# A change to a kernel

A Trainium2 kernel in raw Bass. Each change is traced through the code before it is run; then its result is given, and at the end why.

## The inputs

From the reference program:

~~~python
kernel_name = 'mk_lm_tower_d1_tok_ids768_r4_17db94'
~~~

The reference program's inputs, by name, type and shape:

~~~text
x: int32 [16, 512]
L0_tok_wte: float32 [50257, 192]
L0_tok_W_proj: float32 [512, 192]
L0_tok_ln_w: float32 [192]
L0_tok_ln_b: float32 [192]
L0_tok_W_val: float32 [512, 192]
L0_tok_W_out: float32 [192, 512]
L0_tok_trace0: float32 [8, 64, 64]
L0_attn_w_qkv: float32 [192, 576]
L0_attn_w_out: float32 [192, 192]
L0_ffn_w_fc: float32 [768, 192]
L0_ffn_b_fc: float32 [768]
L0_ffn_w_proj: float32 [192, 768]
L0_ffn_b_proj: float32 [192]
L0_ffn_alpha_e: float32 [3]
L0_ffn_alpha_r: float32 [3]
~~~

## The kernel

This version passes the check below. Parts that the changes do not touch are left out, as marked.

~~~python
from contextlib import ExitStack
import numpy as np
import concourse.bass as bass
from concourse import mybir
F32 = mybir.dt.float32
BF16 = mybir.dt.bfloat16
F32R = mybir.dt.float32r
I32 = mybir.dt.int32
ACT = mybir.ActivationFunctionType
ALU = mybir.AluOpType
AX_X = mybir.AxisListType.X
P = 128
B, S, D = 16, 512, 192
C = D // 2
CH = 8
TS = S // CH
# ... lines 17 to 20 left out
NH, HD = 12, 16
NT = S // P
# ... lines 23 to 25 left out
UPDATE = 0.1 / (B * (S - LAG))
SCALE = float(D) ** -0.5
EMBED = [96, 144, 192]
RATIO = [2, 3, 4]
QPARTS = [0, 0, 1, 0, 1, 2]
KPARTS = [0, 1, 0, 2, 1, 0]
ST = 6 * HD
MAXIMA = NH * NT
STEPS = 24
LATE_MAX_AT = 5
H0_AT = (0, 1)
# ... lines 37 to 44 stand in the diff
VALUES_AT = (6, 10, 13, 19, 22)
LAST_VALUES_AT = 2
MAX_AT = [(1, 0, 0, 0, 1), (1, 0, 0, 2, 0), (0, 0, 0, 0, 1), (2, 0, 0, 0, 1),
          (0, 0, 0, 0, 0), (0, 0, 0, 0, 1), (1, 2, 0, 0, 0), (2, 0, 0, 0, 0),
          (0, 0, 0, 1, 0), (0, 0, 0, 0, 0), (1, 1, 2, 1, 0), (1, 0, 0, 0, 1),
          (0, 0, 0, 1, 0), (2, 2, 0, 0, 2), (1, 0, 0, 0, 0), (1, 0, 0, 0, 0),
          (1, 0, 0, 2, 1), (1, 0, 0, 0, 0), (2, 0, 0, 0, 1), (0, 0, 2, 0, 1),
          (1, 0, 0, 0, 0), (0, 0, 0, 0, 2), (0, 0, 1, 0, 0), (1, 0, 0, 0, 0)]
assert sum(sum(counts) for counts in MAX_AT) == MAXIMA
LOTS = [(0, 8), (8, NH)]
KEY_HEADS = [(0, 4), (4, NH)]
# ... lines 56 to 64 left out
RSQRT_SEED = 0x5F3759DF
NEWTON = 3
RSQRT_STEPS = 1 + 3 * NEWTON
def wait(eng, sem, value):
    if not (isinstance(value, int) and value <= 0):
        eng.wait_ge(sem, value)
def wait_apart(eng, sem, value, passed):
    wait(eng, sem, value)
    if not isinstance(value, int):
        eng.sem_inc(passed, 1)
def tower(nc, ids, wte, wpT, wvT, wpN, woT, t0T, lnw, lnb, wqk, wout, w0T, bfc, w1T, bproj,
# ... lines 76 to 81 stand in the diff
    with ExitStack() as top:
        places = {}
        def sb(name, shape, dt, ctx=top):
            places[name] = -(-nc.sbuf_base // 32) * 32
            return ctx.enter_context(nc.sbuf_tensor(name, shape, dt))
        def sem(name):
            return top.enter_context(nc.semaphore(name))
        ps = top.enter_context(nc.psum_tensor("ps", [P, 8, 512], F32))
        ident = sb("ident", [P, P], F32)
        M_c = sb("M_c", [P, 4, D], F32R)
        w0 = sb("w0", [C, 2, HID], F32)
# ... lines 93 to 100 left out
        lnxf = sb("lnxf", [P, 2, S], F32)
# ... lines 102 to 112 left out
        wide = sb("wide", [P, 2 * B * S], F32)
        passed = sem("passed")
# ... lines 115 to 133 left out
        def mix_start(dve):
            dve.wait_ge(d_al, 32)
            for i in range(3):
                step(dve, dve.tensor_scalar(a[:, 3 * i:3 * i + 3], ar[:, :], ae[:, i:i + 1], None, ALU.mult))
            dve.wait_ge(g_mask, 12)
            step(dve, dve.tensor_scalar(ema[:, :], a[0:C, :], em[:, 0:1], None, ALU.mult))
            for ij in range(9):
                step(dve, dve.tensor_scalar(hma[:, ij, :], hm[:, ij, :], a[:, ij:ij + 1], None, ALU.mult))
# ... lines 142 to 152 left out
        def mix_end(dve):
            dve.wait_ge(d_ffn, 16 * 4)
            dve.tensor_tensor(w0[:, :, :], w0[:, :, :], c0[:, :, :], ALU.mult)
            dve.tensor_tensor(w1[:, :, :], w1[:, :, :], c1[:, :, :], ALU.mult)
            dve.tensor_tensor(b0[:, :], b0[:, :], c0b[:, :], ALU.mult)
            step(dve, dve.tensor_tensor(b1[:, :], b1[:, :], c1b[:, :], ALU.mult))
        with ExitStack() as ph:
# ... lines 160 to 213 left out
            def token_sync(sp):
                sp.dma_start(idx[:, :], ids).then_inc(d_idx, 16)
                for to, of in ((lw[:, :], lnw), (lb[:, :], lnb), (wp[0:C, :, :], wpT), (wv[:, :, :], wvT),
                               (wpn[:, :, :], wpN), (wo[:, :, :], woT), (t0[:, :, :], t0T), (wqk_s[:, :, :], wqk),
                               (wout_s[:, :, :], wout)):
                    sp.dma_start(to, of).then_inc(d_const, 16)
                for to, of in ((w0[:, :, :], w0T), (w1[:, :, :], w1T), (b0[:, :], bfc),
                               (b1[:, :], bproj.to_broadcast([P, D]))):
                    sp.dma_start(to, of).then_inc(d_ffn, 16)
                sp.dma_start(ae[:, :], al_e.to_broadcast([P, 3])).then_inc(d_al, 16)
                sp.dma_start(ar[:, :], al_r.to_broadcast([P, 3])).then_inc(d_al, 16)
# ... lines 225 to 230 left out
            def load_here(sp, n):
                for to, at, c, frm, rows in LNX_PIECES:
                    sp.dma_start(lnxf[at:at + rows, to, 1:S], lnx[frm:frm + rows, c, n * S:(n + 1) * S - 1]).then_inc(d_x, 16)
            def store_lnx(sp, batches):
                for b in batches:
                    sp.dma_start(lnx_d[b, :, :].rearrange("(c p) t -> p c t", c=2), lnx[:, :, b * S:(b + 1) * S]).then_inc(d_lnx[b // 4], 16)
# ... lines 237 to 264 left out
            def token_scalar(act):
# ... lines 266 to 275 left out
                for i in range(2):
                    act.copy(G[0:C + i, i, :], G_ps[i]).then_inc(c_m, 1)
                act.wait_ge(t_m, 2)
                for i in range(2):
                    act.copy(U[:, i, :], ps[0:C, i, :]).then_inc(c_m, 1)
                act.wait_ge(t_m, 4)
                act.copy(X[:, :, :], X_ps).then_inc(c_m, 1)
            def token_vector(dve):
# ... lines 284 to 294 left out
                for c in range(2):
                    dve.tensor_scalar(wp[0:C, c, :], wp[0:C, c, :], lw[:, c:c + 1], None, ALU.mult).then_inc(v_wp, 1)
                dve.tensor_copy(wp[C:C + 1, 1, :], ps[C:C + 1, 6, :]).then_inc(v_wp, 1)
                dve.tensor_scalar(t0[:, :, :], t0[:, :, :], DECAY, None, ALU.mult).then_inc(v_wp, 1)
                dve.wait_ge(t_bw, 2)
                for c in range(2):
                    dve.tensor_tensor(wqk_s[:, c, :], wqk_s[:, c, :], ps[0:C, 7, 0:2 * D], ALU.subtract).then_inc(v_wp, 1)
# ... lines 302 to 304 left out
                for c in range(2):
                    dve.tensor_tensor(wout_c[:, 2 * c + 1, :], wout_s[:, c, :], wout_c[:, 2 * c, :].bitcast(F32),
                                      ALU.subtract).then_inc(v_wo, 1)
# ... lines 308 to 311 left out
                def variances(r, k):
                    wait_apart(dve, v_st, 8 * r + 8, passed)
                    wait_apart(dve, v_xn, 8 * (r - 1), passed)
# ... lines 315 to 318 left out
                def deviations(r, k):
                    y = rstd[k]
                    dve.wait_ge(v_var, r + 1)
                    dve.tensor_scalar(y[:, :].bitcast(I32), ve[k][:, :].bitcast(I32), -0.5, float(RSQRT_SEED),
                                      ALU.mult, ALU.add).then_inc(v_rs, 1)
                    for i in range(NEWTON):
                        dve.wait_ge(v_rs, RSQRT_STEPS * r + 3 * i + 1)
                        dve.tensor_tensor(newt[:, :], y[:, :], y[:, :], ALU.mult).then_inc(v_rs, 1)
                        dve.wait_ge(v_rs, RSQRT_STEPS * r + 3 * i + 2)
                        dve.scalar_tensor_tensor(out=newt[:, :], in0=newt[:, :], scalar=-0.5, in1=ve[k][:, :],
                                                 op0=ALU.mult, op1=ALU.mult).then_inc(v_rs, 1)
                        dve.wait_ge(v_rs, RSQRT_STEPS * r + 3 * i + 3)
                        dve.scalar_tensor_tensor(out=y[:, :], in0=newt[:, :], scalar=1.5, in1=y[:, :],
                                                 op0=ALU.add, op1=ALU.mult).then_inc(v_rs, 1)
                def normalise(r, k):
                    wait_apart(dve, v_rs, RSQRT_STEPS * (r + 1), passed)
                    for i in range(2):
                        dve.wait_ge(t_G, 2 * r + i + 1)
                        for j in range(4):
                            m = 4 * i + j
                            dve.tensor_scalar(xn[:, i, j, 0:D], tile_of(8 * r + m), mv[k][:, m, 0:1],
                                              rstd[k][:, m:m + 1], ALU.subtract, ALU.mult).then_inc(v_xn, 1)
# ... lines 341 to 360 left out
                dve.tensor_scalar(tok[:, TS:TS + LAG, :], tok[:, TS:TS + LAG, :], keep[:, 0:1], None,
                                  ALU.mult).then_inc(v_ag, 4)
# ... lines 363 to 367 left out
                dve.scalar_tensor_tensor(out=trace[:, :, :], in0=trace_ps, scalar=UPDATE, in1=t0[:, :, :],
                                         op0=ALU.mult, op1=ALU.add).then_inc(c_m, 1)
# ... lines 370 to 442 left out
        ve2 = sb("ve2", [P, NT], F32)
        rstd2 = sb("rstd2", [P, NT], F32)
        lx = zc0 = sb("lx_or_zc0", [P, 3, S], F32R)
        x_room, rest_room = sb("x", [P, 3 * S], F32), sb("rest", [P, 3 * S], F32)
        x = x_room[:, :].rearrange("p (c n) -> p c n", c=3)
        rest = rest_room[:, :].rearrange("p (c n) -> p c n", c=3)
        part = [sb(f"part{r}", [P, 3, S], BF16) for r in range(3)]
        atc = sb("atc", [P, 4, S], F32R)
        kaug = [sb(f"kaug{k}", [P, NT, NH, 2 * HD], F32) for k in range(2)]
        mx = sb("mx", [P, NT, NH], F32)
# ... lines 453 to 460 stand in the diff
        E = wide[:, 0:16 * S].rearrange("p (u j i n) -> p u j i n", u=2, j=4, i=2)
        odd = wide[:, 16 * S:16 * S + NH * S].bitcast(BF16).rearrange("p (a h n) -> p a h n", a=2, h=NH)
        qs = [q_even[:, :, :], odd[:, 0, :, :]]
        ks = [k_even[:, :, :], odd[:, 1, :, :]]
        ROWS = ST + 2
        g_ones = sem("g_ones")
        d_h0 = sem("d_h0")
        d_pt = [sem(f"d_pt{r}") for r in range(3)]
        d_st = [sem(f"d_st{g}") for g in range(3)]
        d_m = [sem(f"d_m{k}") for k in range(2)]
# ... lines 471 to 473 left out
        a_lh, l_ll = sem("a_lh"), sem("l_ll")
        d_rs, d_rb = sem("d_rs"), sem("d_rb")
        t_pr, v_x = sem("t_pr"), sem("v_x")
        a_hi = sem("a_hi")
        v_first, d_first = sem("v_first"), sem("d_first")
        p_rest, p_mid, p_lo = sem("p_rest"), sem("p_mid"), sem("p_lo")
        t_kt, a_kt = sem("t_kt"), sem("a_kt")
        t_mx, v_mx = sem("t_mx"), sem("v_mx")
        t_mt = sem("t_mt")
        v_mh, v_mp, a_m = sem("v_mh"), sem("v_mp"), sem("a_m")
# ... lines 484 to 490 stand in the diff
        def tiles(room, k):
            return room[:, k * NT * D:(k + 1) * NT * D].rearrange("p (t e) -> p t e", t=NT)
        hin, yin = [tiles(rest_room, 0), tiles(wide, 0)], [tiles(rest_room, 1), tiles(wide, 1)]
        hs, fz = [tiles(x_room, 0), tiles(wide, 20)], tiles(x_room, 1)
        hb = [tiles(wide, 2 + k) for k in range(2)]
        res = [h0, y]
        act_s = [wide[:, (4 + 4 * k) * NT * D:(4 + 4 * k) * NT * D + HC * S].rearrange("p (m n) -> p m n", m=HC)
                 for k in range(2)]
        def over(name, shape, dt, at):
            return nc.alloc_sbuf_tensor_at(name, shape, dt, offset=at)
        zc = [zc0, over("zc1", [P, 3, S], F32R, places["part0"])]
        act_hi = [over("act_hi0", [P, HC, S], F32R, places["kaug0"]),
                  over("act_hi1", [P, HC, S], F32R, places["wide"] + 12 * NT * D * 4)]
        act_lo = [over("act_lo0", [P, HC, S], F32R, places["kaug0"] + HC * S * 4),
                  over("act_lo1", [P, HC, S], F32R, places["wide"] + 16 * NT * D * 4)]
# ... lines 506 to 523 left out
        def load_sums(sp, n, k):
            wait(sp, f_h, n - 1)
            for to, of in ((hin[k], h0_d), (yin[k], y_d)):
                sp.dma_start(to.rearrange("p t e -> p (t e)"),
                             of[bass.ds(n, 1), :, :].rearrange("o p m -> (o p) m")).then_inc(f_ld[k], 16)
# ... lines 529 to 537 left out
        def ffn_variances(dve, n):
            wait_apart(dve, f_st, NT * n + NT, passed)
# ... lines 540 to 546 left out
        def ffn_normalise(dve, n, k):
            dve.wait_ge(f_rstd, n + 1)
            wait(dve, f_zt, 2 * n)
            for t in range(NT):
                dve.tensor_scalar(fz[:, t, :], hs[k][:, t, :], mv3[:, t, 0:1], rstd3[:, t:t + 1],
                                  ALU.subtract, ALU.mult).then_inc(f_z, 1)
# ... lines 553 to 560 left out
        def ffn_high(act, n, k, c):
# ... lines 562 to 565 left out
            act.copy(zc[k][0:width, c, :], ps[0:width, 4 + c, :]).then_inc(f_zh, 1)
        def ffn_low(dve, n, k):
            for c, (at, to, rows) in enumerate(LOW_PLACES):
                dve.wait_ge(f_zh, 2 * n + c + 1)
                dve.tensor_tensor(zc[k][at:at + rows, to, :], ps[0:rows, 4 + c, :], zc[k][0:rows, c, :].bitcast(F32),
                                  ALU.subtract).then_inc(f_zl, 1)
        def load_rows(eng, par, g, part_no, which):
            parts, stack = ((QPARTS, qs[par]), (KPARTS, ks[par]))[which]
            for r in range(6):
                if parts[r] == part_no:
                    rows = parts_d[part_no, which * D + 64 * g:which * D + 64 * (g + 1), :]
                    eng.dma_start(stack[HD * r:HD * (r + 1), 4 * g:4 * g + 4, :],
                                  rows.rearrange("(h d) t -> d h t", d=HD)).then_inc(d_st[g], 16)
        def attention_sync(sp):
            def load_x(n):
                wait_apart(sp, l_ll, 2 * n, passed)
                rows = lnx_d[bass.ds(n, 1), :, 0:S - 1].rearrange("o d t -> (o d) t")
                sp.dma_start(lnxf[:, 0, 1:S], rows[0:P, :]).then_inc(d_x, 16)
                for half_at in (0, P // 2):
                    sp.dma_start(lnxf[half_at:half_at + P // 2, 1, 1:S], rows[P:D, :]).then_inc(d_x, 16)
            def store_rstd(n):
                wait_apart(sp, p_r2, 2 * n + 2, passed)
                sp.dma_start(rstd_d.rearrange("o (t p) -> p (o t)", p=P), rstd2[:, :],
                             allow_slow_non_contiguous=True).then_inc(d_rs, 16)
            def load_rstd(n):
                wait_apart(sp, v_x, 3 * n, passed)
                wait_apart(sp, d_rs, 16 * n + 16, passed)
                sp.dma_start(rstd_b[:, :], rstd_d.to_broadcast([P, S])).then_inc(d_rb, 16)
            def store_h0(n):
                wait_apart(sp, a_h0, 2 * n + 2, passed)
                sp.dma_start(h0_d[bass.ds(n, 1), :, :].rearrange("o p m -> (o p) m"),
                             h0[:, :, :].rearrange("p t e -> p (t e)")).then_inc(d_h0, 16)
            def store_part(n, r):
                for g in range(3):
                    wait_apart(sp, d_st[g], 192 * n, passed)
                sp.wait_ge((a_hi, p_mid, p_lo)[r], 3 * (n + 1))
                sp.dma_start(parts_d[r, :, :].rearrange("(c p) t -> p c t", p=P),
                             part[r][:, :, :]).then_inc(d_pt[r], 16)
            def load_stacks(n, par, g, part_no):
                wait_apart(sp, d_pt[part_no], 16 * n + 16, passed)
                wait(sp, t_qk, STEPS * (n - 2) + 8 * (g + 1))
                for which in range(2):
                    load_rows(sp, par, g, part_no, which)
            def load_max(n, par, lot):
                lo, hi = LOTS[lot]
                wait_apart(sp, a_m, 2 * n + lot + 1, passed)
                wait(sp, t_qk, STEPS * (n - 1))
# ... lines 613 to 653 stand in the diff
                    for r in (1, 2):
                        store_part(b + 2, r)
                    for r in (1, 2):
# ... lines 657 to 663 stand in the diff
                    for r in range(3):
                        load_stacks(b + 2, par, 1, r)
            store_h0(0)
            sp.wait_ge(l_ll, 2)
            load_here(sp, 1)
            store_rstd(0)
            load_rstd(0)
            sp.wait_ge(a_hi, 2)
            for c in range(2):
                sp.dma_start(parts_d[0, c * P:(c + 1) * P, :], part[0][:, c, :]).then_inc(d_first, 16)
            sp.wait_ge(v_first, 3)
# ... lines 675 to 687 left out
            load_x(2)
# ... lines 689 to 703 left out
                load_stacks(1, 1, 1, r)
            sequence(0, 0, first=True)
            sequence(1, 1)
            with sp.Fori(1, B // 2 - 2) as it:
                sequence(2 * it, 0)
                sequence(2 * it + 1, 1)
            sequence(B - 4, 0)
            sequence(B - 3, 1, ahead=False)
            sequence(B - 2, 0, ahead=False, front=False)
            sp.wait_ge(p_lo, 3 * B)
            sp.wait_ge(d_h0, 16)
# ... lines 715 to 726 stand in the diff
            sp.wait_ge(a_y, 2 * B)
            sp.dma_start(y_d[B - 1, :, :], y[:, :, :].rearrange("p t e -> p (t e)")).then_inc(d_y, 16)
            sp.wait_ge(d_y, 16 * B)
        def attention_gpsimd(pool):
            def lnx_low(n):
                pool.wait_ge(a_lh, 2 * n + 1)
                pool.tensor_tensor(lx[:, 2, :], lnxf[:, 0, :], lx[:, 0, :].bitcast(F32), ALU.subtract).then_inc(l_ll, 1)
                wait_apart(pool, l_ll, 2 * n + 1, passed)
                pool.wait_ge(a_lh, 2 * n + 2)
                pool.tensor_tensor(lx[P // 2:P, 1, :], lnxf[P // 2:P, 1, :], lx[P // 2:P, 1, :].bitcast(F32),
                                   ALU.subtract).then_inc(l_ll, 1)
                wait_apart(pool, l_ll, 2 * n + 2, passed)
            def low(n, c):
                pool.wait_ge(a_ah, 2 * n + c + 1)
                pool.tensor_tensor(atc[:, 2 * c + 1, :], (o_pair, o_one)[c][:, :], atc[:, 2 * c, :].bitcast(F32),
                                   ALU.subtract).then_inc(p_al, 1)
            def norm(n):
                for i in range(2):
                    if i == 0:
                        wait_apart(pool, d_rs, 16 * n, passed)
# ... lines 747 to 749 left out
            def split(n):
                for c in range(3):
                    pool.wait_ge(a_hi, 3 * n + c + 1)
                    wait(pool, p_lo, 3 * n)
                    pool.tensor_tensor(rest[:, c, :], x[:, c, :], part[0][:, c, :], ALU.subtract).then_inc(p_rest, 1)
                    wait_apart(pool, p_rest, 3 * n + c + 1, passed)
                    wait_apart(pool, d_pt[1], 16 * n, passed)
                    pool.tensor_copy(part[1][:, c, :], rest[:, c, :]).then_inc(p_mid, 1)
                for c in range(3):
                    pool.wait_ge(p_mid, 3 * n + c + 1)
                    wait(pool, d_pt[2], 16 * n)
                    pool.tensor_tensor(part[2][:, c, :], rest[:, c, :], part[1][:, c, :], ALU.subtract).then_inc(p_lo, 1)
            lnx_low(0)
            norm(0)
            pool.wait_ge(p_r2, 2)
            pool.wait_ge(t_m, 7)
            pool.memset(ks[0][ST:ROWS, :, :], 1.0).then_inc(g_ones, 1)
            pool.wait_ge(g_ones, 1)
            for i, c in enumerate((0, 2)):
                pool.wait_ge(a_hi, c + 1)
                pool.tensor_tensor(rest[:, c, :], x[:, c, :], part[0][:, c, :], ALU.subtract).then_inc(p_rest, 1 + i)
                pool.wait_ge(p_rest, 1 + 2 * i)
# ... lines 772 to 782 stand in the diff
            for k in range(4):
# ... lines 784 to 790 stand in the diff
            with pool.Fori(3, B) as n:
                lnx_low(n)
                norm(n)
                for c in range(2):
                    low(n - 3, c)
                split(n)
            for n in (B - 3, B - 2):
                for c in range(2):
                    low(n, c)
            pool.wait_ge(v_mix, MIX_STEPS)
            pool.tensor_copy(w0_hi[:, :, :], w0[:, :, :]).then_inc(p_w0, 1)
            pool.wait_ge(p_w0, 1)
            pool.tensor_tensor(w0_lo[:, :, :], w0[:, :, :], w0_hi[:, :, :].bitcast(F32),
                               ALU.subtract).then_inc(p_w0, 1)
            pool.wait_ge(p_w0, 2)
            pool.wait_ge(t_qk, STEPS * (B - 1))
            pool.memset(w0c[P // 2:P, 3, :].bitcast(F32), 0.0).then_inc(p_w0c, 1)
            pool.wait_ge(p_w0c, 1)
            pool.tensor_copy(w1c[:, :, 0, :], w1[:, :, :]).then_inc(p_w1c, 1)
            pool.wait_ge(p_w1c, 1)
# ... lines 811 to 821 stand in the diff
                if i == 0:
                    wait(act, v_s2, NT * n)
                    wait(act, d_h0, 16 * n)
                act.copy(h0[:, 2 * i:2 * i + 2, :],
                         ps[:, bank, 0:2 * D].rearrange("p (t e) -> p t e", t=2)).then_inc(a_h0, 1)
            def lnx_high(n, c):
                act.wait_ge(d_x, 64 * (n + 1) if isinstance(n, int) and n < 2 else 48 * n + 32)
                wait(act, t_pr, 3 * n)
                act.copy(lx[:, c, :], lnxf[:, c, :]).then_inc(a_lh, 1)
            def high(n, c):
                act.wait_ge(v_x, 3 * n + c + 1)
                if c == 0:
                    wait(act, d_pt[0], 16 * n)
                act.copy(part[0][:, c, :], x[:, c, :]).then_inc(a_hi, 1)
            def k_copy(n, par, c):
# ... lines 837 to 839 left out
                act.copy(kaug[par][:, :, lo:hi, 0:HD],
                         mb[:, :].rearrange("p (t h d) -> p t h d", t=NT, h=8)[:, :, 8 - (hi - lo):8, :]).then_inc(a_kt, 1)
            def m_copy(n, lot):
                act.wait_ge(t_mt, 2 * n + lot + 1)
                wait(act, d_m[lot], 32 * n)
                act.copy(mrow[lot][:, :], mb[0:2 * (LOTS[lot][1] - LOTS[lot][0]), :]).then_inc(a_m, 1)
            def y_copy(n, i):
                act.wait_ge(t_op, 2 * n + i + 1)
                wait(act, d_y, 16 * n)
                act.copy(y[:, 2 * i:2 * i + 2, :],
                         mb[:, 0:2 * D].rearrange("p (t e) -> p t e", t=2)).then_inc(a_y, 1)
            def exp(b, s):
                u = s // 4
                act.wait_ge(t_qk, STEPS * b + s + 1)
                if s % 4 == 0:
                    wait(act, t_pv, 6 * b + u - 1)
                act.activation(E[:, u % 2, s % 4, :, :], ps[:, 2 * (s % 2):2 * (s % 2) + 2, :], ACT.Exp,
                               scale=SCALE).then_inc(a_exp, 1)
            def o_copy(n, g):
                act.wait_ge(t_pv, 6 * n + 2 * g + 2)
                if g == 0:
                    wait(act, p_al, 2 * n - 1)
# ... lines 862 to 868 stand in the diff
                if c == 0:
                    wait(act, t_op, 2 * n)
                act.copy(atc[:, 2 * c, :], (o_pair, o_one)[c][:, :]).then_inc(a_ah, 1)
            def sequence(b, par, first=False, front=True, last=False, ahead=True):
                for s in range(STEPS):
                    exp(b, s)
                    if s in (VALUES_AT[1], VALUES_AT[3]):
                        o_copy(b, s // 8 - 1)
                    if s == LATE_MAX_AT:
                        m_copy(b, 1)
                    if s == LAST_VALUES_AT and not first:
                        o_copy(b - 1, 2)
                    if s in H0_AT and front:
# ... lines 882 to 884 left out
                    if s in PROJECT_AT and front:
                        high(b + 2, PROJECT_AT.index(s))
                    if s in HIGH_AT and front and ahead:
                        lnx_high(b + 3, HIGH_AT.index(s))
                    if s in SPLIT_AT and not first:
                        a_high(b - 1, SPLIT_AT.index(s))
                    if s in OUT_AT and not first:
# ... lines 892 to 897 left out
            act.copy(M_c[:, :, :].rearrange("p (c r) e -> p c r e", r=2)[:, :, 0, :], M_ps).then_inc(c_m, 1)
            act.wait_ge(t_m, 6)
            act.copy(MT, MT_ps).then_inc(c_m, 1)
# ... lines 901 to 903 left out
            act.copy(wqk_c[:, :, :].rearrange("p (c r) e -> p c r e", r=2)[:, :, 0, :], N_ps).then_inc(c_m, 1)
# ... lines 905 to 918 left out
                lnx_high(2, c)
            m_copy(0, 0)
            for k in range(4):
                act.wait_ge(d_lnx[k], 64)
            sequence(0, 0, first=True)
            sequence(1, 1)
            with act.Fori(1, B // 2 - 2) as it:
                sequence(2 * it, 0)
                sequence(2 * it + 1, 1)
            sequence(B - 4, 0)
            sequence(B - 3, 1, ahead=False)
# ... lines 930 to 942 stand in the diff
                act.wait_ge(d_y, 16 * (B - 1))
                act.copy(y[:, 2 * i:2 * i + 2, :], ps[:, 7 - i, 0:2 * D].rearrange("p (t e) -> p t e", t=2)).then_inc(a_y, 1)
        def attention_vector(dve):
            def norm(n, i):
                dve.wait_ge(a_h0, 2 * n + i + 1)
                for t in (2 * i, 2 * i + 1):
                    dve.bn_stats(st2[:, t, :], h0[:, t, :]).then_inc(v_s2, 1)
                wait_apart(dve, v_s2, NT * n + 2 * i + 2, passed)
                for t in (2 * i, 2 * i + 1):
                    dve.bn_aggr(mv2[:, t, :], st2[:, t, :]).then_inc(v_a2, 1)
# ... lines 953 to 955 left out
            def lnx_low(n):
                dve.wait_ge(a_lh, 2 * n + 2)
                dve.tensor_tensor(lx[:, 2, :], lnxf[:, 0, :], lx[:, 0, :].bitcast(F32), ALU.subtract).then_inc(l_ll, 1)
                dve.tensor_tensor(lx[P // 2:P, 1, :], lnxf[P // 2:P, 1, :], lx[P // 2:P, 1, :].bitcast(F32),
                                  ALU.subtract).then_inc(l_ll, 1)
            def scale(n, c, bank=7):
# ... lines 962 to 966 left out
                dve.tensor_tensor(x[:, c, :], ps[:, bank, :], rstd_b[:, :], ALU.mult).then_inc(v_x, 1)
            def maxima(n, k):
                dve.wait_ge(t_mx, MAXIMA * n + k + 1)
                dve.tensor_reduce(mx[:, k % NT, k // NT:k // NT + 1], ps[:, 4 + k % 2, :], AX_X,
                                  ALU.max, negate=True).then_inc(v_mx, 1)
            def split_max(n, lot):
                lo, hi = LOTS[lot]
                dve.wait_ge(v_mx, MAXIMA * n + NT * hi)
                wait(dve, t_mt, 2 * (n - 1) + lot + 1)
                dve.tensor_copy(mhi[lot][:, :, :], mx[:, :, lo:hi]).then_inc(v_mh, 1)
                dve.wait_ge(v_mh, 2 * n + lot + 1)
# ... lines 978 to 992 stand in the diff
                    counts = MAX_AT[s]
                    for place in range(5):
                        if place == 0 and s == SPLIT_MAX_AT and not last:
                            split_max(b + 1, 0)
                        if place == 3 and s == H0_AT[1] and front:
                            norm(b + 2, 0)
                        if place == 4:
                            if s == H0_AT[1] + 1 and front:
# ... lines 1001 to 1006 stand in the diff
                                mix(dve, 4 + MIX_AT.index(s))
                                if s == MIX_AT[-1]:
                                    mix_end(dve)
                        if not last:
                            for _ in range(counts[place]):
                                maxima(b + 1, k)
                                k += 1
                if not last:
                    split_max(b + 1, 1)
            dve.wait_ge(c_m, 7)
            for c, rows in enumerate((P, P // 2)):
                dve.tensor_tensor(M_c[0:rows, 2 * c + 1, :], M_ps[0:rows, c, :],
                                  M_c[0:rows, 2 * c, :].bitcast(F32), ALU.subtract).then_inc(v_mw, 1)
# ... lines 1020 to 1022 left out
            for c, rows in enumerate((P, P // 2)):
                dve.tensor_tensor(wqk_c[0:rows, 2 * c + 1, :], N_ps[0:rows, c, :],
                                  wqk_c[0:rows, 2 * c, :].bitcast(F32), ALU.subtract).then_inc(v_mw, 1)
# ... lines 1026 to 1028 left out
            dve.tensor_tensor(rest[:, 1, :], x[:, 1, :], part[0][:, 1, :], ALU.subtract).then_inc(v_first, 1)
# ... lines 1030 to 1032 left out
            dve.tensor_tensor(part[2][:, 1, :], rest[:, 1, :], part[1][:, 1, :], ALU.subtract).then_inc(v_first, 1)
# ... lines 1034 to 1042 left out
            split_max(0, 0)
            for k in range(NT * LOTS[1][0], MAXIMA):
                maxima(0, k)
            split_max(0, 1)
            sequence(0, 0, first=True)
            sequence(1, 1)
            with dve.Fori(1, B // 2 - 2) as it:
                sequence(2 * it, 0)
                sequence(2 * it + 1, 1)
            sequence(B - 4, 0)
            sequence(B - 3, 1)
# ... lines 1054 to 1066 stand in the diff
                    pe.wait_ge(l_ll, 2 * n + 2)
                for j, (w, l_part) in enumerate(USES):
                    last = pe.matmul(ps[:, bank, t * D:(t + 1) * D], lx[:, l_part, (2 * i + t) * P:(2 * i + t + 1) * P],
                                     M_c[:, w, :], start=(j == 0), stop=(j == len(USES) - 1))
                if t == 1:
                    last.then_inc(t_h0, 1)
            def project(n, c, k, bank=7):
                for j in ((0, 1, 2), (3, 4))[k]:
                    w, l_part = USES[j]
                    last = pe.matmul(ps[:, bank, :], wqk_c[:, w, c * P:(c + 1) * P], lx[:, l_part, :],
                                     start=(j == 0), stop=(j == len(USES) - 1))
# ... lines 1078 to 1091 left out
            def max_transpose(n, lot):
                heads = LOTS[lot][1] - LOTS[lot][0]
                pe.wait_ge(v_mp, 4 * n + 2 * lot + 2)
                for t in range(NT):
                    last = pe.transpose(mb[0:2 * heads, t * P:(t + 1) * P],
# ... lines 1097 to 1108 left out
            def values(b, par, u, i):
                if i == 0:
                    if u == 0:
                        pe.wait_ge(a_kt, 2 * b + 2)
                    if u % 2 == 0:
                        wait(pe, a_o, 3 * b + u // 2)
# ... lines 1115 to 1121 left out
            def out_tiles(n, i, t):
                if t == 0:
                    pe.wait_ge(p_al, 2 * n + 2)
                for j, (w, a_part) in enumerate(OUT_USES):
                    last = pe.matmul(mb[:, t * D:(t + 1) * D], atc[:, a_part, (2 * i + t) * P:(2 * i + t + 1) * P],
                                     wout_c[:, w, :], start=(j == 0), stop=(j == len(OUT_USES) - 1))
                if t == 1:
                    last.then_inc(t_op, 1)
            def sequence(b, par, first=False, front=True, last=False):
                k = 0
                for s in range(STEPS):
# ... lines 1133 to 1139 left out
                    for i in range(2):
                        if s in VALUES_AT:
                            values(b, par, VALUES_AT.index(s), i)
                        if s == LAST_VALUES_AT and not first:
                            values(b - 1, 1 - par, 5, i)
                        max_products(1 + i)
                    if s in H0_AT and front:
# ... lines 1147 to 1149 left out
                        else:
                            pe.wait_ge(a_m, 2 * b + 1)
                            if not first:
# ... lines 1153 to 1156 left out
                    if s in KEYS_AT and not last:
                        if s == KEYS_AT[1]:
                            pe.wait_ge(a_kt, 2 * (b + 1) + 1)
                        elif front:
# ... lines 1161 to 1170 left out
                    if s in PROJECT_AT and front:
# ... lines 1172 to 1179 left out
                    if s in OUT_AT and not first:
                        i = OUT_AT.index(s)
                        if i == 0 and front:
# ... lines 1183 to 1192 left out
                    if s == EARLY_MAX_AT and not last:
                        if first:
# ... lines 1195 to 1198 left out
                    if (s in H0_AT + PROJECT_AT and not front) or (s in OUT_AT and first):
# ... lines 1200 to 1215 left out
            for i in range(2):
                for t in range(2):
                    h0_tiles(1, i, t, bank=2 + i)
            for c in range(3):
                for k in range(2):
                    project(1, c, k, bank=(0, 1, 6)[c])
            for k in range(NT * LOTS[0][1]):
                max_scores(0, 0, k)
            pe.wait_ge(a_kt, 2)
            max_transpose(0, 0)
            for k in range(NT * LOTS[1][0], MAXIMA):
# ... lines 1227 to 1233 stand in the diff
                sequence(2 * it, 0)
                sequence(2 * it + 1, 1)
            sequence(B - 4, 0)
            sequence(B - 3, 1)
            sequence(B - 2, 0, front=False)
            sequence(B - 1, 1, front=False, last=True)
            for i in range(2):
                values(B - 1, 1, 5, i)
            for i in range(2):
                ffn_transpose(pe, 0, i)
        def attention_tensor_end(pe):
            pe.wait_ge(a_o, 3 * B)
            pe.wait_ge(a_y, 2 * (B - 1))
            pe.wait_ge(p_al, 2 * B)
            for i in range(2):
                for t in range(2):
                    for j, (w, a_part) in enumerate(OUT_USES):
                        last = pe.matmul(ps[:, 7 - i, t * D:(t + 1) * D], atc[:, a_part, (2 * i + t) * P:(2 * i + t + 1) * P],
                                         wout_c[:, w, :], start=(j == 0), stop=(j == len(OUT_USES) - 1))
                last.then_inc(t_op, 1)
        block = top.enter_context(nc.Block())
        @block.sync
        def _(sp):
            token_sync(sp)
            attention_sync(sp)
            def store(n, k):
                wait_apart(sp, f_res, NT * n + NT, passed)
# ... lines 1261 to 1277 left out
        def _(pool):
# ... lines 1279 to 1284 left out
            def low_act(n, k, m):
# ... lines 1286 to 1288 left out
                pool.tensor_tensor(act_lo[k][:, m, :], act_s[k][:, m, :], act_hi[k][:, m, :].bitcast(F32),
                                   ALU.subtract).then_inc(f_lo, 1)
            def sequence(n, k, ahead=2):
                for m in range(HC):
                    low_act(n, k, m)
                if ahead > 1:
                    ffn_deviations(pool, n + 2)
                if ahead > 0:
# ... lines 1297 to 1306 left out
            sequence(B - 2, 0, ahead=1)
            sequence(B - 1, 1, ahead=0)
        @block.scalar
        def _(act):
# ... lines 1311 to 1321 left out
            def sequence(n, k, first=False, last=False):
                for m in range(HC):
# ... lines 1324 to 1327 left out
                    if first and m == 1:
                        attention_scalar_end(act)
                    if first and m == 3:
                        attention_scalar_last(act)
            sequence(0, 0, first=True)
# ... lines 1333 to 1339 left out
        def _(dve):
# ... lines 1341 to 1350 left out
            def sequence(n, k, first=False, norms=True):
                ffn_low(dve, n + 1, 1 - k)
                for t in range(NT):
                    if not first:
# ... lines 1355 to 1367 left out
            sequence(0, 0, first=True)
# ... lines 1369 to 1377 left out
        def _(pe):
            token_tensor(pe)
            attention_tensor(pe)
            def up(n, k, m):
# ... lines 1382 to 1388 left out
            def down(n, k, t):
# ... lines 1390 to 1399 left out
            def sequence(n, k, first=False, last=False):
                for m in range(HC):
# ... lines 1402 to 1404 left out
                    up(n, k, m)
                    if first and m == 3:
                        attention_tensor_end(pe)
                if not first:
                    for t in range(NT):
                        down(n - 1, 1 - k, t)
            pe.wait_ge(d_w0c, 16 * len(W0_PIECES))
            pe.wait_ge(p_w1c, 2)
            sequence(0, 0, first=True)
# ... lines 1414 to 1420 left out
            for t in range(NT):
                down(B - 1, 1, t)
def layouts(x, wte, W_proj, ln_w, ln_b, W_val, W_out, trace0, w_qkv, w_out, w_fc, b_fc, w_proj, b_proj, ae, ar):
    chunks = lambda w: np.ascontiguousarray(w.reshape(2, C, -1).transpose(1, 0, 2))
    out_rows = w_out.reshape(3, 4, HD, D)
# ... lines 1426 to 1441 left out
def kernel(**inputs):
# ... lines 1443 to 1446 left out
    ins = {k: nc.dram_tensor(k, v.shape, mybir.dt.from_np(v.dtype), kind="ExternalInput").ap()
           for k, v in arrays.items()}
    out = nc.dram_tensor("out", (B, S, D), F32, kind="ExternalOutput").ap()
# ... lines 1450 to 1452 left out
~~~

## The check

Each version is built for the chip and then run in the instruction-level simulator with its race detector on. The run must end, and the outputs must be finite and agree with the reference within bounds. A version can fail by a data race, a semaphore race, a deadlock, NaN or inf, wrong values, a read of memory that it has not written, or a refusal by the build. The simulator fills memory that was never written with NaN and refuses most reads of bytes that still belong to an earlier tile.

## Change 1, to the kernel above

~~~diff
--- before.py
+++ after.py
@@ -37,8 +37,9 @@
 KEYS_AT = (2, 3)
 PROJECT_AT = (8, 10, 12)
 HIGH_AT = (13, 14)
-DIVIDE_AT = (4, 7)
-SPLIT_AT = (5, 9)
+RECIP_AT = 5
+DIVIDE_AT = (8, 9)
+SPLIT_AT = (9, 10)
 OUT_AT = (16, 19)
 EARLY_MAX_AT = 18
 SPLIT_MAX_AT = 16
@@ -76,6 +77,8 @@
           al_e, al_r, out):
     lnx_d = nc.dram_tensor("lnx_d", [B, D, S], F32).ap()
     rstd_d = nc.dram_tensor("rstd_d", [1, S], F32).ap()
+    sums_d = nc.dram_tensor("sums_d", [NH, S], F32).ap()
+    recip_d = nc.dram_tensor("recip_d", [NH, S], F32).ap()
     parts_d = nc.dram_tensor("parts_d", [3, 3 * P, S], BF16).ap()
     h0_d = nc.dram_tensor("h0_d", [B, P, NT * D], F32).ap()
     y_d = nc.dram_tensor("y_d", [B, P, NT * D], F32).ap()
@@ -453,8 +456,9 @@
         mhi = [sb(f"mhi{k}", [P, NT, hi - lo], BF16) for k, (lo, hi) in enumerate(LOTS)]
         mparts = [sb(f"mparts{k}", [P, NT, 2, hi - lo], F32) for k, (lo, hi) in enumerate(LOTS)]
         mrow = [sb(f"mrow{k}", [2 * (hi - lo), S], BF16) for k, (lo, hi) in enumerate(LOTS)]
-        o_pair, sums_pair = sb("o_pair", [P, S], F32), sb("sums_pair", [P, S], F32)
-        o_one, sums_one = sb("o_one", [P, S], F32), sb("sums_one", [P, S], F32)
+        o_pair, recip_pair = sb("o_pair", [P, S], F32), sb("recip_pair", [P, S], F32)
+        o_one, recip_one = sb("o_one", [P, S], F32), sb("recip_one", [P, S], F32)
+        sums = sb("sums", [P, NH * S // P], F32)
         rstd_b = sb("rstd_b", [P, S], F32)
         q_even = sb("q_even", [P, NH, S], BF16)
         k_even = sb("k_even", [P, NH, S], BF16)
@@ -484,7 +488,8 @@
         t_qk, a_exp = sem("t_qk"), sem("a_exp")
         t_pv = sem("t_pv")
         a_o, v_rc, v_at = sem("a_o"), sem("v_rc"), sem("v_at")
-        d_o = [sem(f"d_o{g}") for g in range(3)]
+        d_sums = [sem(f"d_sums{g}") for g in range(3)]
+        d_up, d_small, d_rc, d_wide = sem("d_up"), sem("d_small"), sem("d_rc"), sem("d_wide")
         a_ah, p_al = sem("a_ah"), sem("p_al")
         t_op, a_y = sem("t_op"), sem("a_y")
         mb = ps[:, 7, :]
@@ -613,41 +618,59 @@
                 for r in range(2):
                     sp.dma_start(qs[par][ST + r:ST + r + 1, lo:hi, :],
                                  mrow[lot][r * (hi - lo):(r + 1) * (hi - lo), :]).then_inc(d_m[lot], 16)
-            def shift(to, of, up, down, done):
+            def store_sums(n, g):
+                if g == 0:
+                    wait_apart(sp, d_small, 16 * n, passed)
+                wait_apart(sp, a_o, 3 * n + g + 1, passed)
+                rows = sums_d[8:NH, :] if g == 2 else sums_d[0:8, :].rearrange("(j g) n -> j g n", g=2)[:, g, :]
+                sp.dma_start(rows, (o_pair, o_one, o_one)[g][HD:P:2 * HD, :]).then_inc(d_sums[g], 16)
+            def move_up(n):
+                wait_apart(sp, d_sums[0], 16 * n + 16, passed)
                 for j in range(4):
-                    sp.dma_start(to[32 * j + up:32 * j + up + HD, :], of[32 * j + down:32 * j + down + HD, :]).then_inc(done, 16)
-            def move_first(n):
-                wait_apart(sp, a_o, 3 * n + 1, passed)
-                wait(sp, v_at, 2 * n - 1)
-                shift(sums_pair, o_pair, 0, HD, d_o[0])
-            def move_second(n):
-                wait_apart(sp, d_o[0], 64 * n + 64, passed)
-                sp.wait_ge(a_o, 3 * n + 2)
-                shift(sums_pair, o_one, HD, HD, d_o[1])
-                shift(o_pair, o_one, HD, 0, d_o[1])
-            def move_third(n):
-                wait_apart(sp, a_o, 3 * n + 3, passed)
-                wait(sp, v_at, 2 * n)
-                shift(sums_one, o_one, 0, HD, d_o[2])
+                    sp.dma_start(o_pair[32 * j + HD:32 * j + 32, :], o_one[32 * j:32 * j + HD, :]).then_inc(d_up, 16)
+            def load_small(n):
+                wait_apart(sp, d_rc, 16 * n, passed)
+                for g in range(3):
+                    wait_apart(sp, d_sums[g], 16 * n + 16, passed)
+                sp.dma_start(sums[:, :], sums_d.rearrange("(a u) n -> a (u n)", u=3)
+                             .rearrange("a (p m) -> (a p) m", m=NH * S // P)).then_inc(d_small, 16)
+            def store_recip(n):
+                wait_apart(sp, d_wide, 32 * n, passed)
+                wait_apart(sp, v_rc, n + 1, passed)
+                sp.dma_start(recip_d.rearrange("(a u) n -> a (u n)", u=3)
+                             .rearrange("a (p m) -> (a p) m", m=NH * S // P), sums[:, :]).then_inc(d_rc, 16)
+            def load_wide(n):
+                wait_apart(sp, v_at, 2 * n, passed)
+                wait_apart(sp, d_rc, 16 * n + 16, passed)
+                for to, at, rows, of in ((recip_pair, 0, 8, HD), (recip_one, 8, 4, 2 * HD)):
+                    sp.dma_start(to[:, :], recip_d[at:at + rows, :].rearrange("(a o) n -> a o n", o=1)
+                                 .to_broadcast([rows, of, S])).then_inc(d_wide, 16)
             def store_y(n):
                 wait_apart(sp, a_y, 2 * n + 2, passed)
                 sp.dma_start(y_d[bass.ds(n, 1), :, :].rearrange("o p m -> (o p) m"),
                              y[:, :, :].rearrange("p t e -> p (t e)")).then_inc(d_y, 16)
             def sequence(b, par, ahead=True, first=False, front=True, last=False):
+                if ahead:
+                    load_x(b + 3)
                 if front:
                     store_h0(b + 2)
                 if not first:
-                    move_third(b - 1)
-                if ahead:
-                    load_x(b + 3)
+                    store_sums(b - 1, 2)
                 if front:
                     store_rstd(b + 2)
+                if not first:
+                    load_small(b - 1)
+                if front:
                     load_rstd(b + 2)
                 load_max(b, par, 1)
+                if not first:
+                    store_recip(b - 1)
                 if not last:
                     for r in range(3):
                         load_stacks(b + 1, 1 - par, 2, r)
-                move_first(b)
+                if not first:
+                    load_wide(b - 1)
+                store_sums(b, 0)
                 if front:
                     store_part(b + 2, 0)
                     load_stacks(b + 2, par, 0, 0)
@@ -657,7 +680,8 @@
                         load_stacks(b + 2, par, 0, r)
                 if not last:
                     load_max(b + 1, 1 - par, 0)
-                move_second(b)
+                store_sums(b, 1)
+                move_up(b)
                 if not first:
                     store_y(b - 1)
                 if front:
@@ -715,12 +739,15 @@
             sp.wait_ge(d_y, 16)
             load_sums(sp, 0, 0)
             sequence(B - 1, 1, ahead=False, front=False, last=True)
+            store_sums(B - 1, 2)
+            load_small(B - 1)
+            store_recip(B - 1)
             sp.wait_ge(p_w0, 2)
             sp.wait_ge(p_w0c, 1)
             for to, at, r, of, frm, n in W0_PIECES:
                 part_w = (w0_hi, w0_lo)[r]
                 sp.dma_start(w0c[at:at + n, to, :].bitcast(F32), part_w[frm:frm + n, of, :].bitcast(F32)).then_inc(d_w0c, 16)
-            move_third(B - 1)
+            load_wide(B - 1)
             sp.wait_ge(d_h0, 16 * B)
             sp.wait_ge(d_y, 16 * (B - 1))
         def attention_sync_end(sp):
@@ -772,11 +799,9 @@
                 pool.tensor_copy(part[1][:, c, :], rest[:, c, :]).then_inc(p_mid, 1 + i)
                 pool.wait_ge(p_mid, 1 + 2 * i)
                 pool.tensor_tensor(part[2][:, c, :], rest[:, c, :], part[1][:, c, :], ALU.subtract).then_inc(p_lo, 1 + i)
-            pool.memset(sums_one[:, :], 1.0).then_inc(g_ones, 1)
-            pool.wait_ge(g_ones, 2)
             for k in range(2):
                 pool.memset(kaug[k][:, :, :, HD:2 * HD], 1.0).then_inc(g_ones, 1)
-                pool.wait_ge(g_ones, 3 + k)
+                pool.wait_ge(g_ones, 2 + k)
             pool.wait_ge(v_first, 3)
             norm(1)
             split(1)
@@ -784,7 +809,7 @@
                 pool.wait_ge(d_lnx[k], 64)
             pool.wait_ge(p_lo, 6)
             pool.memset(ks[1][ST:ROWS, :, :], 1.0).then_inc(g_ones, 1)
-            pool.wait_ge(g_ones, 5)
+            pool.wait_ge(g_ones, 4)
             lnx_low(2)
             norm(2)
             split(2)
@@ -811,11 +836,12 @@
             pool.tensor_tensor(w1c[:, :, 1, :], w1[:, :, :], w1c[:, :, 0, :].bitcast(F32),
                                ALU.subtract).then_inc(p_w1c, 1)
             ffn_deviations(pool, 0)
-            low(B - 1, 0)
         def attention_gpsimd_end(pool):
-            pool.wait_ge(a_ah, 2 * B)
-            pool.tensor_tensor(atc[:, 3, :], o_one[:, :], atc[:, 2, :].bitcast(F32), ALU.subtract).then_inc(p_al, 1)
-            pool.wait_ge(p_al, 2 * B)
+            for c in range(2):
+                pool.wait_ge(a_ah, 2 * B - 1 + c)
+                pool.tensor_tensor(atc[:, 2 * c + 1, :], (o_pair, o_one)[c][:, :], atc[:, 2 * c, :].bitcast(F32),
+                                   ALU.subtract).then_inc(p_al, 1)
+                pool.wait_ge(p_al, 2 * B - 1 + c)
         def attention_scalar(act):
             def h0_copy(n, i, bank=7):
                 act.wait_ge(t_h0, 2 * n + i + 1)
@@ -862,7 +888,8 @@
                 elif g == 1:
                     wait(act, p_al, 2 * n)
                 else:
-                    act.wait_ge(d_o[1], 128 * n + 128)
+                    act.wait_ge(d_up, 64 * n + 64)
+                    act.wait_ge(d_sums[1], 16 * n + 16)
                 act.copy((o_pair, o_one, o_one)[g][:, :], ps[:, 6, :]).then_inc(a_o, 1)
             def a_high(n, c):
                 act.wait_ge(v_at, 2 * n + c + 1)
@@ -930,13 +957,15 @@
             sequence(B - 2, 0, front=False)
             sequence(B - 1, 1, front=False, last=True)
             o_copy(B - 1, 2)
-            a_high(B - 1, 0)
             act.wait_ge(t_pr, 3 * B)
             for c in range(2):
                 ffn_high(act, 0, 0, c)
         def attention_scalar_end(act):
-            act.wait_ge(v_at, 2 * B)
-            act.copy(atc[:, 2, :], o_one[:, :]).then_inc(a_ah, 1)
+            for c in range(2):
+                act.wait_ge(v_at, 2 * B - 1 + c)
+                if c == 0:
+                    act.wait_ge(t_op, 2 * (B - 1))
+                act.copy(atc[:, 2 * c, :], (o_pair, o_one)[c][:, :]).then_inc(a_ah, 1)
         def attention_scalar_last(act):
             for i in range(2):
                 act.wait_ge(t_op, 2 * B - 1 + i)
@@ -978,15 +1007,15 @@
                 dve.tensor_copy(mparts[lot][:, :, 0, :], mhi[lot][:, :, :]).then_inc(v_mp, 1)
                 dve.tensor_tensor(mparts[lot][:, :, 1, :], mx[:, :, lo:hi], mhi[lot][:, :, :],
                                   ALU.subtract).then_inc(v_mp, 1)
+            def reciprocals(n):
+                wait_apart(dve, d_small, 16 * n + 16, passed)
+                dve.reciprocal(sums[:, :], sums[:, :]).then_inc(v_rc, 1)
             def divide(n, c):
                 if c == 0:
-                    wait_apart(dve, d_o[1], 128 * n + 128, passed)
-                else:
-                    wait_apart(dve, d_o[2], 64 * n + 64, passed)
-                heads, sums = ((o_pair, sums_pair), (o_one, sums_one))[c]
-                dve.reciprocal(sums[:, :], sums[:, :]).then_inc(v_rc, 1)
-                dve.wait_ge(v_rc, 2 * n + c + 1)
-                dve.tensor_tensor(heads[:, :], heads[:, :], sums[:, :], ALU.mult).then_inc(v_at, 1)
+                    wait_apart(dve, d_up, 64 * n + 64, passed)
+                    dve.wait_ge(d_wide, 32 * n + 32)
+                heads, recip = ((o_pair, recip_pair), (o_one, recip_one))[c]
+                dve.tensor_tensor(heads[:, :], heads[:, :], recip[:, :], ALU.mult).then_inc(v_at, 1)
             def sequence(b, par, first=False, front=True, last=False):
                 k = 0
                 for s in range(STEPS):
@@ -1001,6 +1030,8 @@
                                 norm(b + 2, 1)
                             if s in PROJECT_AT and front:
                                 scale(b + 2, PROJECT_AT.index(s))
+                            if s == RECIP_AT and not first:
+                                reciprocals(b - 1)
                             if s in DIVIDE_AT and not first:
                                 divide(b - 1, DIVIDE_AT.index(s))
                             if s in MIX_AT and last:
@@ -1054,13 +1085,14 @@
             sequence(B - 2, 0, front=False)
             sequence(B - 1, 1, front=False, last=True)
             dve.wait_ge(t_kt, 2 * B)
-            divide(B - 1, 0)
             ffn_sums(dve, 0, 0)
             ffn_statistics(dve, 0, 0)
             ffn_variances(dve, 0)
             ffn_normalise(dve, 0, 0)
+            reciprocals(B - 1)
             ffn_low(dve, 0, 0)
-            divide(B - 1, 1)
+            for c in range(2):
+                divide(B - 1, c)
         def attention_tensor(pe):
             def h0_tiles(n, i, t, bank=7):
                 if i == 0 and t == 0:
@@ -1227,7 +1259,7 @@
                 max_scores(0, 0, k)
             pe.wait_ge(v_x, 6)
             pe.wait_ge(a_h0, 4)
-            pe.wait_ge(g_ones, 5)
+            pe.wait_ge(g_ones, 4)
             sequence(0, 0, first=True)
             sequence(1, 1)
             with pe.Fori(1, B // 2 - 2) as it:
~~~

### Trace

1. Hunks in order.
- Constants: `RECIP_AT = 5`, `DIVIDE_AT = (8, 9)`, `SPLIT_AT = (9, 10)`.
- DRAM: `sums_d`, `recip_d`, each [12, 512].
- SBUF: `sums_pair`/`sums_one` become `recip_pair`/`recip_one`; new `sums` [128, 48], 192 B.
- Semaphores: `d_o` goes; `d_sums[3]`, `d_up`, `d_small`, `d_rc`, `d_wide` come.
- SP: the three moves become `store_sums`, `move_up`, `load_small`, `store_recip`, `load_wide`; `load_x` moves first; the tail is rearranged.
- Pool: the `sums_one` memset goes, `g_ones` counts drop, and `low(B-1, 0)` moves to the end function.
- ACT: `o_copy` g=2 waits change; `a_high(B-1, 0)` moves to the end function.
- DVE: `reciprocals` is split from `divide`; the tail is reordered. PE: `g_ones` 4.

2. Shapes. `[HD:P:2*HD, :]` names partitions 16, 48, 80, 112, four rows, one per 32-row block; the `kaug` columns `HD:2*HD` are ones, so these rows hold sums. For g=0 and 1 the DRAM rows are 2j+g; for g=2 they are 8..11. `sums_d` regrouped is 4 x 1536, then 128 x 48, contiguous, and it fills all of `sums`. `store_recip` uses the same mapping.

3. Does the broadcast match the head rows? `recip_pair` takes rows 0..7, 16 copies each, so partition 32j+16g carries row 2j+g. `move_up` puts g=1 heads at 32j+16 of `o_pair`. `recip_one` takes rows 8..11, 32 copies each. Both match. Sum rows of `o_one` become about 1 instead of the sum; both are finite and differ only in rows that held no head values before either. The weight rows facing them are filled in omitted lines.

4. Is the operand legal? Source [8, 16, 512] with step 0 goes to destination [128, 512]. The SBUF side keeps partitions in dim 0 alone, which is what the Trainium skill's DMA page demands, and a source may repeat. Equal ranks are not required: `qs[par][ST + r:ST + r + 1, lo:hi, :]` takes a two-dim `mrow` slice. That precedent differs only by a unit dim, so splitting 128 against 8 x 16 stays a small builder risk.

5. DRAM reuse. `store_sums(n, 0)` waits `d_small` 16n, so the previous read of `sums_d` has landed. `load_small` waits all three `d_sums` at 16n+16. `store_recip` waits `d_wide` 32n and `v_rc` n+1. `load_wide` waits `d_rc` 16n+16 and `v_at` 2n. n=0: the zero waits vanish. n=7: 112, 128, 224, 8, 128, 14. n=15: 240, 256, 480, 16, 256, 30. Each is the complete count, as DMA completion requires. The in-place reciprocal reaches `divide` only through two DMAs and `d_wide`.

6. `o_pair` and `o_one`. `move_up` waits `d_sums[0]` and follows the `a_o` 3n+2 wait on SP, so row 32j+16 is stored before it is overwritten. ACT overwrites `o_one` for g=2 only after `d_up` 64n+64 (four DMAs) and `d_sums[1]`. `divide` for c=1 rests on the c=0 wait for `d_wide`, whose chain contains `d_sums[2]` and hence `a_o` 3n+3. The next `o_copy(n+1, 0)` waits `p_al` 2n+1; g=1 waits `p_al` 2n+2. All readers are covered.

7. Can an increment outrun a wait? The next `d_up` increment comes after `a_o` 3(n+1)+1, hence after `p_al`, `a_ah` and `v_at` of n, so after DVE's wait. The next `d_small` is after `d_rc`, hence `v_rc`. The next `d_wide` is after `v_at` 2n+2. Closed.

8. Does the steady state hang, b=7? SP: `load_x(10)` needs `l_ll` 20, from `lnx_low(9)`, fed by ACT steps 13 and 14 of sequence 6. `store_h0(9)` needs steps 0 and 1. `store_sums(6, 2)` needs `a_o` 21, ACT step 2. `store_rstd(9)` needs Pool `norm(9)`, fed by DVE through step 2. `load_small(6)` then frees DVE at step 5. `load_max(7, 1)` needs ACT `m_copy` at step 5; `store_recip(6)` needs DVE step 5; `load_wide(6)` needs only `v_at` 12. So DVE's wait at step 8 depends on nothing later. `scale` precedes `divide` at step 8, and `load_rstd` precedes `load_wide`.

9. ACT step 10 runs `o_copy(7, 0)` before `a_high(6, 1)`. It waits `p_al` 13, from `low(6, 0)`, whose `a_high(6, 0)` ran at ACT step 9. No cycle. PE at `OUT_AT` 16 needs `p_al` 14, after ACT step 10. First trip: `load_x(3)` now precedes `store_h0(2)` and needs `l_ll` 6, from Pool's prologue `lnx_low(2)`, which needs `g_ones` 4 and `split(1)`, fed before SP's sequences.

10. `g_ones`: `ks[0]` 1, `kaug` 2 and 3, `ks[1]` 4. Waits 1, 2, 3, 4 and PE's 4 agree. `sums_one` has no remaining reader; `recip_one` is written whole.

11. Tail. SP `store_recip(15)` needs `v_rc` 16, from DVE after `ffn_normalise`, which needs Pool's `ffn_deviations(pool, 0)`; none needs the `w0c` DMAs behind it. `ffn_low` needs ACT's `ffn_high`, before the feed-forward sequence. `load_wide(15)` follows `w0c`; DVE divides, ACT copies after block m=1 with `t_op` 30 for `atc`, Pool subtracts, PE waits `p_al` 32 after m=3. No loop appears.

12. Does a feed-forward overlay hit `o_pair`, now alive longer? `act_lo0` begins HC*2048 B past `kaug0`. Spacing of `act_hi1` and `act_lo1`, 4*768 floats, suggests HC=6, so it starts at `mx` and block m=1 covers bytes 2048..4095. `mx` 192, `mhi` 64+32, `mparts` 256+128 and `mrow` 1024+1024 put `o_pair` at 2720..4767, inside `act_lo0`. Only Pool's `low_act` writes there. Pool's `sequence(n, k, ahead=2)` has no first-trip branch, so `attention_gpsimd_end` probably precedes it, but its call line is omitted. On that order `low_act` follows both divides, ACT's copies and Pool's reads. The open point is that unseen line.

13. Space grows by 192 B and the total cannot be formed. ACT's three waits before the g=2 copy have a like in `h0_copy`, with `t_h0`, `v_s2`, `d_h0`.

14. Weighing: no printed line fails. The riskiest new access is the in-place `divide` of `o_one` against the DMAs reading it, closed by `dve.wait_ge(d_wide, 32 * n + 32)`. The remaining doubts are the broadcast shape and the omitted place of `attention_gpsimd_end`. The forecast is a pass.

Verdict before the run: it passes the check (chance of passing: 80 in 100).

### Result

The version passed the check.

## Why change 1 passed

A near version failed with a semaphore race:

~~~text
SemaphoreRace: SP (I-294) waits for semaphore $178 d_sums >= 16, which can be met by SP (I-254) (incremented it to 16) and also by SP (I-292) (incremented it to 32): on hardware the wait may pass after either.
~~~

From that version to this one:

~~~diff
--- before.py
+++ after.py
@@ -489,5 +489,6 @@
         t_pv = sem("t_pv")
         a_o, v_rc, v_at = sem("a_o"), sem("v_rc"), sem("v_at")
-        d_sums, d_up, d_small, d_rc, d_wide = sem("d_sums"), sem("d_up"), sem("d_small"), sem("d_rc"), sem("d_wide")
+        d_sums = [sem(f"d_sums{g}") for g in range(3)]
+        d_up, d_small, d_rc, d_wide = sem("d_up"), sem("d_small"), sem("d_rc"), sem("d_wide")
         a_ah, p_al = sem("a_ah"), sem("p_al")
         t_op, a_y = sem("t_op"), sem("a_y")
@@ -623,18 +624,19 @@
                 wait_apart(sp, a_o, 3 * n + g + 1, passed)
                 rows = sums_d[8:NH, :] if g == 2 else sums_d[0:8, :].rearrange("(j g) n -> j g n", g=2)[:, g, :]
-                sp.dma_start(rows, (o_pair, o_one, o_one)[g][HD:P:2 * HD, :]).then_inc(d_sums, 16)
+                sp.dma_start(rows, (o_pair, o_one, o_one)[g][HD:P:2 * HD, :]).then_inc(d_sums[g], 16)
             def move_up(n):
-                wait_apart(sp, d_sums, 48 * n + 16, passed)
+                wait_apart(sp, d_sums[0], 16 * n + 16, passed)
                 for j in range(4):
                     sp.dma_start(o_pair[32 * j + HD:32 * j + 32, :], o_one[32 * j:32 * j + HD, :]).then_inc(d_up, 16)
             def load_small(n):
                 wait_apart(sp, d_rc, 16 * n, passed)
-                wait_apart(sp, d_sums, 48 * n + 48, passed)
-                sp.dma_start(sums[:, :], sums_d.rearrange("(a u) n -> a u n", u=3).rearrange("a u n -> a (u n)")
+                for g in range(3):
+                    wait_apart(sp, d_sums[g], 16 * n + 16, passed)
+                sp.dma_start(sums[:, :], sums_d.rearrange("(a u) n -> a (u n)", u=3)
                              .rearrange("a (p m) -> (a p) m", m=NH * S // P)).then_inc(d_small, 16)
             def store_recip(n):
                 wait_apart(sp, d_wide, 32 * n, passed)
                 wait_apart(sp, v_rc, n + 1, passed)
-                sp.dma_start(recip_d.rearrange("(a u) n -> a u n", u=3).rearrange("a u n -> a (u n)")
+                sp.dma_start(recip_d.rearrange("(a u) n -> a (u n)", u=3)
                              .rearrange("a (p m) -> (a p) m", m=NH * S // P), sums[:, :]).then_inc(d_rc, 16)
             def load_wide(n):
@@ -888,5 +890,5 @@
                 else:
                     act.wait_ge(d_up, 64 * n + 64)
-                    act.wait_ge(d_sums, 48 * n + 32)
+                    act.wait_ge(d_sums[1], 16 * n + 16)
                 act.copy((o_pair, o_one, o_one)[g][:, :], ps[:, 6, :]).then_inc(a_o, 1)
             def a_high(n, c):
~~~

The change could most easily have broken at the handover of the sum rows through `sums_d`. Three stores of one sequence are issued by SP, and g=0 and g=1 can be in flight together. `move_up` may overwrite rows of `o_pair` only after the g=0 store has read them. What keeps this right is one semaphore per store: `then_inc(d_sums[g], 16)` with `wait_apart(sp, d_sums[0], 16 * n + 16, passed)`. Before `d_sums[0]` rises again, `store_sums` with g=0 waits `d_small` at 16n, and `load_small` had waited for all three counts, so each wait has a single possible source.

In the near version all three stores increment one `d_sums`, and `move_up` waits for 48n+16. The message shows that wait at n=0: `d_sums >= 16` can be met by I-254 or by I-292. Only `store_sums` increments `d_sums`, so these are the g=0 and g=1 stores, both issued before `move_up`. Apart from `d_sums`, the lines that differ only write the same regrouping of `sums_d` and `recip_d` in one `rearrange` instead of two. The rule comes from the message, and the Trainium skill's DMA page supports it: DMAs in flight together that share a semaphore can fill each other's count, and completion is not in issue order. On a chip the overwrite could then start before the g=0 store had read its rows (not run).

The trace in hindsight. The forecast was right. Steps 5 to 7 decided it: full counts on separate semaphores, and the next increments ordered behind the waits. Step 7 recounted `d_up`, `d_small` and `d_wide` but left out `d_sums`, the very one that raced in the near version; step 5 gives the needed facts (`d_small` 16n before g=0 stores again), without drawing the conclusion. Recounted values agree: n=7 gives 112, 128, 224, 8, 128, 14; `o_pair` begins 2720 bytes past `mx`. Step 8's "needs only `v_at` 12" leaves out the `d_rc` wait of `load_wide`, which the preceding `store_recip` meets. Steps 3, 11 and 12 rested partly on left-out lines, step 12 also on a guessed HC of 6. The result settles, for the simulator, the broadcast operand that step 4 left open and the placing of `attention_gpsimd_end`.

To carry over. When several DMAs of one round replace others and a wait must single out one of them, check that every increment the wait does not count, another DMA's on a shared semaphore or the next round's, is ordered after that wait or after the increments that it counts.
